# A change to a kernel

A Trainium2 kernel in raw Bass. Each change is traced through the code before it is run; then its result is given, and at the end why.

## The inputs

From the reference program:

~~~python
kernel_name = 'mk_gnn_preln_d1_gnn_r64_0878eb'
_drawn_inputs = setup_inputs
def setup_inputs(seed: int=0):
    np.random.seed(seed)
    _w = jnp.asarray
    def _rec_inputs():
        import jax
        import jax.numpy as jnp
        _gk = jax.random.key(seed)
        x = -0.000202 + 1 * jax.random.normal(jax.random.fold_in(_gk, 1), (100000, 64), jnp.float32)
        src = jax.random.randint(jax.random.fold_in(_gk, 2), (25000,), 0, 100000, jnp.int32)
        dst = jax.random.randint(jax.random.fold_in(_gk, 3), (25000,), 0, 100000, jnp.int32)
        _o = jnp.argsort(dst, stable=True)
        src = src[_o]
        dst = dst[_o]
        edge_attr_32 = 0.000189758 + 1.00013 * jax.random.normal(jax.random.fold_in(_gk, 11), (25000, 32), jnp.float32)
        return (x, src, dst, edge_attr_32)
    x, src, dst, edge_attr_32 = _rec_inputs()
    def _L0_gnn_setup():
        import jax, jax.numpy as jnp
        import numpy as np
        N_NODES = 100000
        N_EDGES = 25000
        NODE_F = 64
        EDGE_F = 32
        BN_EPS = 1e-05
        key = jax.random.key(seed)
        ks = jax.random.split(key, 8)
        in_dim = 2 * NODE_F + EDGE_F
        scale = 1.0 / np.sqrt(in_dim)
        return {'node_attrs': jax.random.normal(ks[0], (N_NODES, NODE_F), jnp.float32), 'edge_index': jax.random.randint(ks[1], (2, N_EDGES), 0, N_NODES, jnp.int64), 'edge_attrs': jax.random.normal(ks[2], (N_EDGES, EDGE_F), jnp.float32), 'W_f': jax.random.normal(ks[3], (in_dim, NODE_F), jnp.float32) * scale, 'b_f': jnp.zeros((NODE_F,), jnp.float32), 'W_s': jax.random.normal(ks[4], (in_dim, NODE_F), jnp.float32) * scale, 'b_s': jnp.zeros((NODE_F,), jnp.float32), 'gamma': jnp.ones((NODE_F,), jnp.float32), 'beta': jnp.zeros((NODE_F,), jnp.float32)}
    _L0_gnn_all = _L0_gnn_setup()
    _L0_gnn_in = {k: v for k, v in _L0_gnn_all.items() if k in ('W_f', 'b_f', 'W_s', 'b_s', 'gamma', 'beta')}
    del _L0_gnn_all
    return {'x': x, 'src': src, 'dst': dst, 'edge_attr_32': edge_attr_32, 'L0_gnn_W_f': _L0_gnn_in['W_f'], 'L0_gnn_b_f': _L0_gnn_in['b_f'], 'L0_gnn_W_s': _L0_gnn_in['W_s'], 'L0_gnn_b_s': _L0_gnn_in['b_s'], 'L0_gnn_gamma': _L0_gnn_in['gamma'], 'L0_gnn_beta': _L0_gnn_in['beta']}
def setup_inputs(seed=0):
    import zlib
    import numpy as np
    out = dict(_drawn_inputs(seed))
    spreads = {'L0_gnn_b_f': (0.0, 0.8),
     'L0_gnn_b_s': (0.0, 0.8),
     'L0_gnn_gamma': (1.0, 0.2),
     'L0_gnn_beta': (0.0, 0.1)}
    factors = {}
    for name, (base, spread) in spreads.items():
        noise = np.random.default_rng([zlib.crc32(name.encode()), seed]).standard_normal(out[name].shape)
        drawn = base * np.exp(spread * noise) if base else spread * noise
        out[name] = jnp.asarray(drawn.astype(out[name].dtype))
    for name, factor in factors.items():
        out[name] = (out[name] * factor).astype(out[name].dtype)
    return out
~~~

## The kernel

This version passes the check below. Parts that the changes do not touch are left out, as marked.

~~~python
from contextlib import ExitStack
import concourse.bass as bass
from concourse import mybir
F32 = mybir.dt.float32
BF16 = mybir.dt.bfloat16
I32 = mybir.dt.int32
ALU = mybir.AluOpType
ACT = mybir.ActivationFunctionType
AX = mybir.AxisListType
P = 128
NODES, EDGES, F, EF = 100000, 25000, 64, 32
EPS = 1e-5
TILES = 4
GATHERED = 2 * TILES
BULK = 16
ROWS = GATHERED + BULK
E_COLS = EDGES // P
E_REST = EDGES - P * E_COLS
ALL_TILES = E_COLS + 1
GROUPS = ALL_TILES // TILES
LAST = GROUPS - 1
N_ROWS = NODES // P
N_REST = NODES - P * N_ROWS
LAST_ROWS = N_ROWS - BULK * LAST
UNROLL = 6
ITERS = LAST // UNROLL
SKEW = 4
STEPS = GROUPS + SKEW
SLOTS = 3
G_SLOTS = 6
SPILL = 19
KEPT_ROWS = (GROUPS - SPILL) * BULK
ACC_FIRST = 8
CATCH_UP = (24, 32, 40)
ZERO_PARTS = 16
ZERO_EARLY = 5
DUMP = (TILES + 1) * P
# ... lines 38 to 40 left out
S_BLK = 32
K_BLK = 32
BLOCKS = [(r, min(S_BLK, SPILL * BULK - r)) for r in range(0, SPILL * BULK, S_BLK)]
SPILLED_BLOCKS = len(BLOCKS)
BLOCKS += [(r, min(K_BLK, N_ROWS - r)) for r in range(SPILL * BULK, N_ROWS, K_BLK)]
NB = len(BLOCKS)
M_BUFS = 9
SQ_ROWS = 20
SQ_BANKS = (4, 5, 6)
Y_ROWS = 32
BANK_ROWS = 8
PSUM_BANKS = 8
Y_FIRST = 4
Y_BLOCK = 12
Y_AHEAD = 2
SPLIT = 3
class Group:
    def __init__(self, it, off):
        self.it, self.off = it, off
    def back(self, n):
        return Group(self.it, self.off - n)
    @property
    def known(self):
        return isinstance(self.it, int)
    @property
    def n(self):
        return self.it * UNROLL + self.off
    def slot(self, ring):
        return self.off % ring
    def uses(self, ring):
        return self.it * (UNROLL // ring) + self.off // ring
    def exists(self):
        return not self.known or 0 <= self.n < GROUPS
    def nodes(self):
        return not self.known or SKEW <= self.n < STEPS
    @property
    def first_row(self):
        return 0 if self.exists() else GATHERED
    @property
    def end_row(self):
        return ROWS if self.nodes() else GATHERED
def wait_group(eng, sem, g, per=1):
    if not g.known or g.n >= 0:
        eng.wait_ge(sem, per * (g.n + 1) if per > 1 else g.n + 1)
def in_steps(g):
    return not g.known or 0 <= g.n < STEPS
def run_groups(eng, step, extra):
    for u in range(UNROLL):
        step(Group(0, u))
    with eng.Fori(1, ITERS) as it:
        for u in range(UNROLL):
            step(Group(it, u))
    for u in range(GROUPS - LAST + extra):
        step(Group(ITERS, u))
def build(nc, x, src, dst, ea, w_f, b_f, w_s, b_s, gamma, beta, out, msgs, y_spill):
    x_rows = x[0:P * N_ROWS, :].rearrange("(p r) f -> p r f", p=P)
    ea_tiles = ea[0:P * E_COLS, :].rearrange("(p t) f -> p t f", p=P)
    m_rows = msgs[0:P * N_ROWS, :].rearrange("(p r) f -> p r f", p=P)
    out_rows = out[0:P * N_ROWS, :].rearrange("(p r) f -> p r f", p=P)
    with ExitStack() as outer:
        def sem(name):
            return outer.enter_context(nc.semaphore(name))
        def keep(name, shape, dt=F32):
            return outer.enter_context(nc.sbuf_tensor(name, shape, dt))
        y_kept = keep("y_kept", [P, KEPT_ROWS, F])
        ones = keep("ones", [P, P])
        ident = keep("ident", [P, P])
# ... lines 108 to 114 left out
def stage_one(nc, sem, x, src, dst, ea, w_f, b_f, w_s, b_s, msgs, y_spill,
              x_rows, ea_tiles, m_rows, y_kept, ones, ident, eps_col, one_col, msg_sum):
    with ExitStack() as ctx:
        def sb(name, shape, dt=F32):
            return ctx.enter_context(nc.sbuf_tensor(name, shape, dt))
        def ps(name, shape):
            return ctx.enter_context(nc.psum_tensor(name, shape, F32))
# ... lines 122 to 219 left out
        X_LAST, EA_LAST = 2, 3
        block = ctx.enter_context(nc.Block(no_gpsimd_drain=True))
        @block.sync
        def _(sp):
# ... lines 224 to 240 left out
            def load_nodes(g):
                slot = g.slot(SLOTS)
                wait_group(sp, y_done, g.back(SLOTS))
                if g.known and g.n == STEPS - 1:
                    sp.dma_start(xn[:, slot, 0:LAST_ROWS, :],
                                 x_rows[:, BULK * LAST:N_ROWS, :]).then_inc(x_loaded[slot], 16)
                    sp.dma_start(xn[0:N_REST, slot, LAST_ROWS, :],
                                 x[P * N_ROWS:NODES, :]).then_inc(x_loaded[slot], 16)
                else:
                    sp.dma_start(xn[:, slot, :, :],
                                 x_rows[:, bass.ds((g.n - SKEW) * BULK, BULK), :]).then_inc(x_loaded[slot], 16)
# ... lines 252 to 264 left out
            def load(g):
                if g.nodes():
                    load_nodes(g)
                if g.exists():
                    load_edges(g)
            whole = N_ROWS // BULK * BULK
            def zero_table(u):
                n = whole // ZERO_PARTS
                sp.dma_start(m_rows[:, u * n:(u + 1) * n, :].rearrange("p (n r) f -> p n (r f)", r=BULK),
                              zeros[:, :].unsqueeze(1).to_broadcast([P, n // BULK, BULK * F])
                              ).then_inc(table_zeroed, 16)
                if u == ZERO_PARTS - 1:
                    sp.dma_start(m_rows[:, whole:N_ROWS, :],
                                  zeros[:, 0:(N_ROWS - whole) * F].rearrange("p (r f) -> p r f", f=F)
                                  ).then_inc(table_zeroed, 16)
                    over = (N_REST + DUMP) // 96
                    sp.dma_start(msgs[P * N_ROWS:NODES + DUMP, :].rearrange("(p r) f -> p (r f)", p=96),
                                  zeros[0:96, 0:over * F]).then_inc(table_zeroed, 16)
# ... lines 283 to 299 left out
        def _(pool):
            pool.sem_inc(slots_free, UNROLL - 1)
            pool.memset(ident[:, :], 0.0).then_inc(masks_set, 1)
            pool.memset(upto[:, :], 1.0).then_inc(masks_set, 1)
            pool.wait_ge(masks_set, 2)
            pool.affine_select(out=ident[:, :], in_=ident[:, :], compare_op=ALU.not_equal, fill=1.0,
                               base=0, pattern=[[-1, P]], channel_multiplier=1).then_inc(masks_made, 1)
            pool.affine_select(out=upto[:, :], in_=upto[:, :], compare_op=ALU.is_ge, fill=0.0,
                               base=0, pattern=[[-1, P]], channel_multiplier=1).then_inc(masks_made, 1)
            def gather(n, tiles):
                if n >= G_SLOTS:
                    pool.wait_ge(centred, n - G_SLOTS + 1)
                for j in tiles:
                    for c in range(2):
                        pool.indirect_dma_start(
                            xg[:, n % G_SLOTS, 2 * j + c, :], None, x,
                            bass.IndirectOffsetOnAxis(ap=ids[:, c, n * TILES + j:n * TILES + j + 1], axis=0),
                        ).then_inc(gathered[n % G_SLOTS], 16)
            def accumulate(n):
                pool.wait_ge(comb_copied, n + 1)
                pool.wait_ge(target_done, n + 1)
                if n:
                    pool.wait_ge(accumulated, 16 * TILES * n)
                pool.sem_inc(slots_free, 1)
                for j in range(TILES):
                    pool.indirect_dma_start(
                        msgs, bass.IndirectOffsetOnAxis(ap=target[:, n % UNROLL, j:j + 1], axis=0),
                        comb[:, n % UNROLL, j, :], None, compute_op=ALU.add,
                    ).then_inc(accumulated, 16)
            pool.wait_ge(ids_main, 32)
            behind = 0
            for n in range(GROUPS):
                if n == LAST:
                    pool.wait_ge(ids_rest, 64)
                gather(n, range(0, TILES // 2))
                if n in CATCH_UP:
                    accumulate(behind)
                    behind += 1
                gather(n, range(TILES // 2, TILES))
                if n == ACC_FIRST:
                    pool.wait_ge(table_zeroed, 16 * (ZERO_PARTS + 2))
                if n >= ACC_FIRST:
                    accumulate(behind)
                    behind += 1
            for n in range(behind, GROUPS):
                accumulate(n)
            pool.wait_ge(accumulated, 16 * ALL_TILES)
        @block.vector
        def _(dve):
# ... lines 349 to 380 left out
            def stage_sources(g):
                wait_group(dve, target_done, g.back(UNROLL))
                dve.tensor_copy(own_b[:, g.slot(UNROLL), :, :], src_b[:, :, bass.ds(g.n * TILES, TILES)])
                dve.tensor_copy(own[:, g.slot(UNROLL), :],
                                src_f[:, bass.ds(g.n * TILES, TILES)]).then_inc(own_staged, 1)
            def less_mean(g, rows, x_of):
                n = rows.stop - rows.start
                return dve.scalar_tensor_tensor(
                    out=xc[:, g.slot(2), rows, :], in0=row_sum[:, rows].unsqueeze(2).to_broadcast([P, n, F]),
                    scalar=-1.0 / F, in1=x_of, op0=ALU.mult, op1=ALU.add)
            def centre_nodes(g):
                slot, rows = g.slot(SLOTS), slice(GATHERED, ROWS)
                extra = 16 * (X_LAST - 1) if g.known and g.n == STEPS - 1 else 0
                dve.wait_ge(x_loaded[slot], 16 * (g.uses(SLOTS) - len(range(slot, SKEW, SLOTS))) + 16 + extra)
                wait_group(dve, centred, g.back(1))
                dve.tensor_reduce(row_sum[:, rows], xn[:, slot, :, :], AX.X, ALU.add).then_inc(nodes_summed, 1)
                wait_group(dve, nodes_summed, g.back(SKEW))
                wait_group(dve, y_done, g.back(2))
                ins = less_mean(g, rows, xn[:, slot, :, :])
                if not g.exists():
                    ins.then_inc(centred, 1)
            def centre_edges(g):
                slot, rows = g.slot(G_SLOTS), slice(0, GATHERED)
                dve.wait_ge(gathered[slot], 16 * GATHERED * g.uses(G_SLOTS) + 16 * GATHERED)
                wait_group(dve, centred, g.back(1))
                dve.tensor_reduce(row_sum[:, rows], xg[:, slot, :, :], AX.X, ALU.add).then_inc(edges_summed, 1)
                wait_group(dve, edges_summed, g)
                wait_group(dve, z_turned, g.back(2))
                less_mean(g, rows, xg[:, slot, :, :]).then_inc(centred, 1)
            def sum_squares(g):
                wait_group(dve, squared, g)
                wait_group(dve, lnv_done, g.back(1))
                rows = slice(g.first_row, g.end_row)
                dve.tensor_reduce(row_ssq[:, rows], sq[:, rows, :], AX.X, ALU.add).then_inc(ssq_done, 1)
            def count_not_later(g, b):
                if b == 0:
                    wait_group(dve, src_spread, g)
                    wait_group(dve, later_done, g.back(1))
                ins = dve.scalar_tensor_tensor(
                    out=not_later[:, b, :], in0=ps_src[:, b, :], scalar=own[:, g.slot(UNROLL), b:b + 1],
                    in1=upto[:, :], op0=ALU.is_equal, op1=ALU.mult, accum_out=no_later[:, b:b + 1])
                if b == TILES - 1:
                    ins.then_inc(not_later_done, 1)
# ... lines 424 to 438 left out
            def softplus(g):
                wait_group(dve, spl_done, g)
                wait_group(dve, msg_done, g.back(1))
                wait_group(dve, gate_done, g.back(1))
                dve.scalar_tensor_tensor(out=soft[:, :, :], in0=ps_v[g.slot(2)][:, :, :], scalar=0.0, in1=spl[:, :, :],
                                         op0=ALU.max, op1=ALU.add).then_inc(soft_done, 1)
            def normalise(g):
                wait_group(dve, rstd_done, g)
                rows = slice(g.first_row, g.end_row)
                h = xc[:, g.slot(2), rows, :]
                dve.scalar_tensor_tensor(out=h, in0=h, scalar=0.0,
                                         in1=row_rstd[:, rows].unsqueeze(2)
                                         .to_broadcast([P, g.end_row - g.first_row, F]),
                                         op0=ALU.max, op1=ALU.mult).then_inc(h_done, 1)
# ... lines 453 to 469 left out
            def message(g):
                wait_group(dve, gate_done, g)
                wait_group(dve, comb_done, g.back(1))
                dve.tensor_tensor(msg[:, :, :], gate[:, :, :], soft[:, :, F:2 * F], ALU.mult).then_inc(msg_done, 1)
# ... lines 474 to 499 left out
            dve.tensor_scalar(w_e[:, :, 0:F], w_e[:, :, 0:F], -1.0, None, ALU.mult)
            dve.tensor_scalar(b_row[:, 0:F], b_row[:, 0:F], -1.0, None, ALU.mult).then_inc(prep, 1)
            dve.memset(ones_r[:, :], 1.0)
            dve.wait_ge(prep, 8)
            for k in range(SPLIT):
                dve.tensor_copy(b_part[:, k, :], b_row[:, :] if k == 0 else b_left[:, k, :]).then_inc(prep, 1)
                dve.wait_ge(prep, 9 + 2 * k)
                if k < SPLIT - 1:
                    dve.tensor_tensor(b_left[:, k + 1, :], b_row[:, :] if k == 0 else b_left[:, k, :],
                                      b_part[:, k, :], ALU.subtract).then_inc(prep, 1)
                    dve.wait_ge(prep, 10 + 2 * k)
            for k in range(SPLIT):
# ... lines 512 to 531 left out
            dve.tensor_reduce(msg_sum[:, :], ps_sum[:, :, :].rearrange("p t f -> p f t"), AX.X,
                              ALU.add).then_inc(sum_kept, 1)
        @block.scalar
        def _(act):
# ... lines 536 to 544 left out
            def square(g):
                wait_group(act, centred, g)
                wait_group(act, ssq_done, g.back(1))
                rows = slice(g.first_row, g.end_row)
                act.activation(sq[:, rows, :], xc[:, g.slot(2), rows, :], ACT.Square).then_inc(squared, 1)
            def rstd(g):
                wait_group(act, ssq_done, g)
                wait_group(act, rstd_done, g.back(1))
                rows = slice(g.first_row, g.end_row)
                act.activation(row_lnv[:, rows], row_ssq[:, rows], ACT.Ln, bias=eps_col[:, 0:1],
                               scale=1.0 / F).then_inc(lnv_done, 1)
                wait_group(act, lnv_done, g)
                wait_group(act, h_done, g.back(1))
                act.activation(row_rstd[:, rows], row_lnv[:, rows], ACT.Exp, scale=-0.5).then_inc(rstd_done, 1)
            def gates(g):
                wait_group(act, soft_done, g)
                wait_group(act, msg_done, g.back(1))
                act.activation(gate[:, :, :], soft[:, :, 0:F], ACT.Exp, scale=-1.0).then_inc(gate_done, 1)
            def copy_turned(g):
                wait_group(act, ea_turned, g)
                wait_group(act, v_done, g.back(1))
                act.activation(ea_t[:, :], ps_e, ACT.Copy).then_inc(ea_copied, 1)
                wait_group(act, z_turned, g)
                act.activation(z_t[:, :, :], ps_z[:, :, :], ACT.Copy).then_inc(z_copied, 1)
            def softplus_log(g):
                wait_group(act, v_done, g)
                wait_group(act, soft_done, g.back(1))
                act.activation(spl[:, :, :], ps_v[g.slot(2)][:, :, :], ACT.Abs).then_inc(spl_steps, 1)
                act.wait_ge(spl_steps, 2 * g.n + 1)
                act.activation(spl[:, :, :], spl[:, :, :], ACT.Exp, scale=-1.0).then_inc(spl_steps, 1)
                act.wait_ge(spl_steps, 2 * g.n + 2)
                act.activation(spl[:, :, :], spl[:, :, :], ACT.Ln, bias=one_col[:, 0:1]).then_inc(spl_done, 1)
# ... lines 577 to 589 left out
            def copy_comb(g):
                wait_group(act, comb_done, g)
                wait_group(act, slots_free, g)
                act.activation(comb[:, g.slot(UNROLL), :, :], ps_c, ACT.Copy).then_inc(comb_copied, 1)
            def spill(g):
                wait_group(act, y_done, g)
                row = (g.n - SKEW) * BULK
                act.dma_start(y_spill[:, bass.ds(row, BULK), :],
                              y_kept[:, bass.ds(row, BULK), :]).then_inc(spilled, 16)
            def step(g, spills):
                if in_steps(g.back(1)):
# ... lines 601 to 628 left out
        def _(pe):
# ... lines 630 to 632 left out
            pe.matmul(ps_sum[:, :, :].rearrange("p t f -> p (t f)"), zeros[:, 0:P], zeros[:, 0:TILES * F], start=True, stop=True,
                      skip_group_check=True).then_inc(sum_started, 1)
            def turn_edges(g):
                extra = 16 * (EA_LAST - 1) if g.known and g.n == LAST else 0
                pe.wait_ge(ea_loaded[g.slot(SLOTS)], 16 * g.uses(SLOTS) + 16 + extra)
                wait_group(pe, ea_copied, g.back(1))
                wait_group(pe, comb_copied, g.back(2))
                pe.transpose(ps_e, eas[:, g.slot(SLOTS), :, :].rearrange("p t f -> p (t f)"),
                             ident[:, :]).then_inc(ea_turned, 1)
            def spread_sources(g):
                wait_group(pe, same_done, g.back(1))
                wait_group(pe, not_later_done, g.back(1))
                wait_group(pe, own_staged, g)
                for j in range(TILES):
                    for c in range(2):
                        ins = pe.matmul(ps_src[:, j, :], own_b[:, g.slot(UNROLL), c, j:j + 1].to_broadcast([P, P]),
                                        ident_b[:, :], start=(c == 0), stop=(c == 1))
                ins.then_inc(src_spread, 1)
            def turn_z(g):
                wait_group(pe, h_done, g)
                wait_group(pe, z_copied, g.back(1))
                for j in range(TILES):
                    ins = pe.transpose(ps_z[:, j, :],
                                       xc[:, g.slot(2), 2 * j:2 * j + 2, :].rearrange("p c f -> p (c f)"),
                                       ident[:, :])
                ins.then_inc(z_turned, 1)
            def products(g):
                wait_group(pe, soft_done, g.back(2))
                v = ps_v[g.slot(2)]
                wait_group(pe, ea_copied, g)
                wait_group(pe, z_copied, g)
                pe.matmul(v[:, :, :], ones_r[:, :], b_cast[:, :].unsqueeze(1).to_broadcast([SPLIT, TILES, 2 * F]),
                          start=True, stop=True)
                pe.matmul(v[:, :, :], ea_t[:, :], w_e[:, :, :], start=False, stop=True, skip_group_check=True)
                for j in range(TILES):
                    ins = pe.matmul(v[:, j, :], z_t[:, j, :], w_z[:, :], start=False, stop=True,
                                    skip_group_check=True)
                ins.then_inc(v_done, 1)
# ... lines 671 to 685 left out
            def step(g):
                if g.back(3).exists():
                    combine(g.back(3))
                if g.back(1).exists():
                    turn_z(g.back(1))
                    turn_edges(g.back(1))
                    products(g.back(1))
                    spread_sources(g.back(1))
            run_groups(pe, step, 3)
def stage_two(nc, sem, msgs, y_spill, gamma, beta, out, m_rows, out_rows, y_kept, ones, ident, eps_col, msg_sum):
    with ExitStack() as ctx:
        def sb(name, shape, dt=F32):
            return ctx.enter_context(nc.sbuf_tensor(name, shape, dt))
        m_buf = sb("m_buf", [P, M_BUFS, max(n for _, n in BLOCKS), F])
        m_rest = sb("m_rest", [N_REST, F])
        sq_acc = sb("sq_acc", [P, BANK_ROWS, F])
        sq_row = sb("sq_row", [P, F])
        gam = sb("gam", [P, F])
        bet = sb("bet", [P, F])
# ... lines 705 to 709 left out
        shift = sb("shift", [P, F])
        part = sb("part", [P, SPLIT, F], BF16)
        left = sb("left", [P, SPLIT, F])
        shift_row = sb("shift_row", [P, F], BF16)
        ones_b = sb("ones_b", [SPLIT, P], BF16)
        gram_diag = sb("gram_diag", [P, 2, F])
        ps_all = ctx.enter_context(nc.psum_tensor("ps_all", [P, 2 * Y_ROWS, F], F32))
        ps_sq = [ps_all[:, i * BANK_ROWS:(i + 1) * BANK_ROWS, :] for i in SQ_BANKS]
        last_bank = (PSUM_BANKS - 1) * BANK_ROWS
        ps_gram = ps_all[:, last_bank:last_bank + 2, :].rearrange("p r f -> p (r f)")
        ps_tot = ps_all[:, last_bank + 2, :]
        m_loaded = [sem(f"m_loaded{i}") for i in range(M_BUFS)]
        rest_loaded = sem("rest_loaded")
        affine_loaded = sem("affine_loaded")
        y_loaded = [sem(f"y_loaded{i}") for i in range(SPILLED_BLOCKS)]
        rows_squared = sem("rows_squared")
        acc_cleared = sem("acc_cleared")
        rows_added = sem("rows_added")
        acc_reduced = sem("acc_reduced")
        block_crossed = sem("block_crossed")
        diag_taken = sem("diag_taken")
        total_ready = sem("total_ready")
        var_ready = sem("var_ready")
        ln_ready = sem("ln_ready")
        rstd_ready = sem("rstd_ready")
        chain = sem("chain")
        shift_ready = sem("shift_ready")
        split_done = sem("split_done")
        scaled = sem("scaled")
        y_taken = sem("y_taken")
        y_summed = sem("y_summed")
        added = sem("added")
        rest_done = sem("rest_done")
        stored = [sem(f"stored{i}") for i in range(M_BUFS)]
        rest_stored = sem("rest_stored")
        def squared_rows(b):
            n = BLOCKS[b][1]
            return BANK_ROWS if b == NB - 1 else n * SQ_ROWS // S_BLK
        chunks = [(b, r, min(BANK_ROWS, squared_rows(b) - r)) for b in range(NB)
                  for r in range(0, squared_rows(b), BANK_ROWS)]
        def chunks_of(b):
            return len([c for c in chunks if c[0] <= b])
        held = list(range(NB - M_BUFS, NB))
        order = held + list(range(SPILLED_BLOCKS, NB - M_BUFS)) + list(range(SPILLED_BLOCKS))
        assert len(order) == NB
        rest_row = (LAST - SPILL) * BULK + LAST_ROWS
        def buf_of(i):
            return order[i] % M_BUFS if i < M_BUFS else order[i % M_BUFS] % M_BUFS
        def loads_of(i):
            b = buf_of(i)
            return len([k for k in range(NB) if k % M_BUFS == b]) + len(
                [k for k in range(M_BUFS, i + 1) if buf_of(k) == b])
        def stores_of(i):
            return len([k for k, _, _ in y_parts if k <= i and buf_of(k) == buf_of(i)])
        def y_of(b):
            n = BLOCKS[b][1]
            r0 = BLOCKS[b if b >= SPILLED_BLOCKS else order[takes[b]]][0] - SPILL * BULK
            return y_kept[:, r0:r0 + n, :]
        takes = {}
# ... lines 769 to 772 left out
        def part_rows(i):
            return {0: BANK_ROWS, 1: Y_ROWS // 2, NB - 2: BANK_ROWS, NB - 1: BANK_ROWS}.get(i, Y_ROWS)
        y_parts = [(i, r, min(part_rows(i), BLOCKS[b][1] - r)) for i, b in enumerate(order)
                   for r in range(0, BLOCKS[b][1], part_rows(i))]
        def sums_of(i):
            return len([k for k, _, _ in y_parts if k <= i])
        bank_of = []
        for _, _, n in y_parts:
            bank_of.append(sum((m + BANK_ROWS - 1) // BANK_ROWS for _, _, m in y_parts[:len(bank_of)]) % PSUM_BANKS)
            assert bank_of[-1] * BANK_ROWS + n <= PSUM_BANKS * BANK_ROWS
        def banks(k):
            return set(range(bank_of[k], bank_of[k] + (y_parts[k][2] + BANK_ROWS - 1) // BANK_ROWS))
        def ps_y(k):
            return ps_all[:, bank_of[k] * BANK_ROWS:bank_of[k] * BANK_ROWS + y_parts[k][2], :]
        def held_by(k):
            return max([j + 1 for j in range(k) if banks(j) & banks(k)], default=0)
        block = ctx.enter_context(nc.Block())
        @block.sync
        def _(sp):
            for b, (r0, n) in enumerate(BLOCKS):
                if b == M_BUFS:
                    sp.dma_start(m_rest[:, :], msgs[P * N_ROWS:NODES, :]).then_inc(rest_loaded, 16)
                    for to, row in ((gam, gamma), (bet, beta)):
                        sp.dma_start(to[:, :], row.rearrange("(a f) -> a f", a=1).to_broadcast([P, F])
                                     ).then_inc(affine_loaded, 16)
                if b >= M_BUFS:
                    sp.wait_ge(rows_squared, chunks_of(b - M_BUFS))
                    sp.wait_ge(block_crossed, b - M_BUFS + 1)
                sp.dma_start(m_buf[:, b % M_BUFS, 0:n, :], m_rows[:, r0:r0 + n, :]).then_inc(m_loaded[b % M_BUFS], 16)
            def load_y(b):
                r0, n = BLOCKS[b]
                sp.wait_ge(y_taken, sums_of(takes[b]))
                sp.dma_start(y_of(b), y_spill[:, r0:r0 + n, :]).then_inc(y_loaded[b], 16)
            for b in y_loads[:Y_AHEAD]:
                load_y(b)
            for i in range(M_BUFS, NB):
                r0, n = BLOCKS[order[i]]
                sp.wait_ge(stored[buf_of(i)], 16 * stores_of(i - M_BUFS))
                sp.dma_start(m_buf[:, buf_of(i), 0:n, :], m_rows[:, r0:r0 + n, :]).then_inc(m_loaded[buf_of(i)], 16)
                for b in y_loads[Y_AHEAD + i - M_BUFS:Y_AHEAD + i - M_BUFS + 1]:
                    load_y(b)
        @block.scalar
        def _(act):
            for k, (b, r, n) in enumerate(chunks):
                if k >= len(ps_sq):
                    act.wait_ge(rows_added, k - len(ps_sq) + 1)
                act.wait_ge(m_loaded[b % M_BUFS], 16 * (b // M_BUFS + 1))
                act.activation(ps_sq[k % len(ps_sq)][:, 0:n, :], m_buf[:, b % M_BUFS, r:r + n, :], ACT.Square
                               ).then_inc(rows_squared, 1)
            act.wait_ge(var_ready, 1)
            act.activation(lnv[:, :], var[:, :], ACT.Ln, bias=eps_col[:, 0:1]).then_inc(ln_ready, 1)
            act.wait_ge(ln_ready, 1)
            act.activation(var[:, :], lnv[:, :], ACT.Exp, scale=-0.5).then_inc(rstd_ready, 1)
            for k, (i, r, n) in enumerate(y_parts):
                r0 = BLOCKS[order[i]][0] + r
                act.wait_ge(added, k + 1)
                act.dma_start(out_rows[:, r0:r0 + n, :], m_buf[:, buf_of(i), r:r + n, :]).then_inc(stored[buf_of(i)], 16)
            act.wait_ge(rest_done, 3)
            act.dma_start(out[P * N_ROWS:NODES, :], m_rest[:, :]).then_inc(rest_stored, 16)
            for k in range(M_BUFS):
                last = max(i for i in range(NB) if buf_of(i) == k)
                act.wait_ge(stored[k], 16 * stores_of(last))
            act.wait_ge(rest_stored, 16)
        @block.tensor
        def _(pe):
            def add_rows(k):
                i, r, n = y_parts[k]
                for c in range(0, n, BANK_ROWS):
                    w = min(BANK_ROWS, n - c)
                    ins = pe.matmul(ps_y(k)[:, c:c + w, :], ident[:, :], y_of(order[i])[:, r + c:r + c + w, :],
                                    start=True, stop=False, skip_group_check=True)
                ins.then_inc(y_taken, 1)
            def add_shift(k):
                _, _, n = y_parts[k]
                for c in range(0, n, BANK_ROWS):
                    w = min(BANK_ROWS, n - c)
                    ins = pe.matmul(ps_y(k)[:, c:c + w, :], ones_b[:, :],
                                    shift_row[0:SPLIT, :].unsqueeze(1).to_broadcast([SPLIT, w, F]),
                                    start=False, stop=True, skip_group_check=True)
                ins.then_inc(y_summed, 1)
            def cross(rows, w, start):
                return pe.matmul(ps_gram[0:w, 0:w], rows, rows, start=start, stop=True, skip_group_check=True)
            for b in range(NB):
                pe.wait_ge(m_loaded[b % M_BUFS], 16 * (b // M_BUFS + 1))
                n = BLOCKS[b][1]
                for r in range(squared_rows(b), n, 2):
                    w = min(2, n - r)
                    ins = cross(m_buf[:, b % M_BUFS, r:r + w, :].rearrange("p r f -> p (r f)"), w * F,
                                b == 0 and r == squared_rows(0))
                ins.then_inc(block_crossed, 1)
                if b == M_BUFS:
                    pe.wait_ge(rest_loaded, 16)
                    cross(m_rest[:, :], F, False)
                if Y_BLOCK <= b < Y_BLOCK + Y_FIRST:
                    add_rows(b - Y_BLOCK)
            pe.wait_ge(acc_reduced, 1)
            pe.wait_ge(diag_taken, 1)
            pe.matmul(ps_tot, ones[:, :], sq_row[:, :], start=True, stop=False)
            for c in range(2):
                ins = pe.matmul(ps_tot, ones[:, :], gram_diag[:, c, :], start=False, stop=(c == 1))
            ins.then_inc(total_ready, 1)
            pe.wait_ge(rows_added, len(chunks))
            add_rows(Y_FIRST)
            pe.wait_ge(split_done, SPLIT)
            for k in range(Y_FIRST + 1):
                add_shift(k)
            for k in range(Y_FIRST + 1, len(y_parts)):
                b = order[y_parts[k][0]]
                if b < SPILLED_BLOCKS:
                    pe.wait_ge(y_loaded[b], 16)
                if held_by(k):
                    pe.wait_ge(added, held_by(k))
                add_rows(k)
                add_shift(k)
        @block.vector
        def _(dve):
            dve.memset(ones_b[:, :], 1.0)
            dve.memset(sq_acc[:, :, :], 0.0).then_inc(acc_cleared, 1)
            dve.tensor_scalar(mean[:, :], msg_sum[:, :], 1.0 / NODES, None, ALU.mult).then_inc(chain, 1)
            dve.wait_ge(chain, 1)
            dve.tensor_tensor(mean2[:, :], mean[:, :], mean[:, :], ALU.mult).then_inc(chain, 1)
            dve.wait_ge(acc_cleared, 1)
            for k, (_, _, n) in enumerate(chunks):
                dve.wait_ge(rows_squared, k + 1)
                if k:
                    dve.wait_ge(rows_added, k)
                dve.tensor_tensor(sq_acc[:, 0:n, :], sq_acc[:, 0:n, :], ps_sq[k % len(ps_sq)][:, 0:n, :],
                                  ALU.add).then_inc(rows_added, 1)
            dve.wait_ge(rows_added, len(chunks))
            dve.tensor_reduce(sq_row[:, :], sq_acc[:, :, :].rearrange("p r f -> p f r"), AX.X,
                              ALU.add).then_inc(acc_reduced, 1)
            dve.wait_ge(block_crossed, NB)
            dve.tensor_tensor(gram_diag[:, :, :].rearrange("p r f -> p (r f)"), ps_gram, ident[:, :],
                              ALU.mult).then_inc(diag_taken, 1)
            dve.wait_ge(chain, 2)
            dve.wait_ge(total_ready, 1)
            dve.scalar_tensor_tensor(out=var[:, :], in0=ps_tot, scalar=1.0 / NODES, in1=mean2[:, :],
                                     op0=ALU.mult, op1=ALU.subtract).then_inc(var_ready, 1)
            dve.wait_ge(rstd_ready, 1)
            dve.wait_ge(affine_loaded, 32)
            dve.tensor_tensor(scale[:, :], var[:, :], gam[:, :], ALU.mult).then_inc(chain, 1)
            dve.wait_ge(chain, 3)
            dve.tensor_tensor(mean2[:, :], mean[:, :], scale[:, :], ALU.mult).then_inc(chain, 1)
            dve.wait_ge(chain, 4)
            dve.tensor_tensor(shift[:, :], bet[:, :], mean2[:, :], ALU.subtract).then_inc(shift_ready, 1)
            dve.wait_ge(shift_ready, 1)
            for k in range(SPLIT):
                dve.tensor_copy(part[:, k, :], shift[:, :] if k == 0 else left[:, k, :]).then_inc(chain, 1)
                dve.wait_ge(chain, 5 + 2 * k)
                if k < SPLIT - 1:
                    dve.tensor_tensor(left[:, k + 1, :], shift[:, :] if k == 0 else left[:, k, :], part[:, k, :],
                                      ALU.subtract).then_inc(chain, 1)
                    dve.wait_ge(chain, 6 + 2 * k)
            for k in range(SPLIT):
                if k == 0:
                    ins = dve.tensor_scalar(shift_row[:, :], part[:, k, :], ident[:, k:k + 1], None, ALU.mult)
                else:
                    ins = dve.scalar_tensor_tensor(out=shift_row[:, :], in0=part[:, k, :], scalar=ident[:, k:k + 1],
                                                   in1=shift_row[:, :], op0=ALU.mult, op1=ALU.add)
                ins.then_inc(split_done, 1)
                dve.wait_ge(split_done, k + 1)
            for k, (i, r, n) in enumerate(y_parts):
                m = m_buf[:, buf_of(i), r:r + n, :]
                dve.wait_ge(m_loaded[buf_of(i)], 16 * loads_of(i))
                dve.tensor_tensor(m, m, scale[:, :].unsqueeze(1).to_broadcast([P, n, F]), ALU.mult).then_inc(scaled, 1)
                dve.wait_ge(scaled, k + 1)
                dve.wait_ge(y_summed, k + 1)
                dve.tensor_tensor(m, m, ps_y(k), ALU.add).then_inc(added, 1)
            dve.tensor_tensor(m_rest[:, :], m_rest[:, :], scale[0:N_REST, :], ALU.mult).then_inc(rest_done, 1)
            dve.wait_ge(rest_done, 1)
            dve.tensor_tensor(m_rest[:, :], m_rest[:, :], y_kept[0:N_REST, rest_row, :], ALU.add).then_inc(rest_done, 1)
            dve.wait_ge(rest_done, 2)
            dve.tensor_tensor(m_rest[:, :], m_rest[:, :], shift[0:N_REST, :], ALU.add).then_inc(rest_done, 1)
_INS = ["x", "src", "dst", "edge_attr_32", "L0_gnn_W_f", "L0_gnn_b_f", "L0_gnn_W_s", "L0_gnn_b_s",
        "L0_gnn_gamma", "L0_gnn_beta"]
def kernel(**inputs):
# ... lines 949 to 953 left out
    for name in _INS:
        a = _np.ascontiguousarray(inputs[name])
        arrays[f"in_{name}_dram"] = a
        args.append(nc.dram_tensor(f"in_{name}_dram", a.shape, mybir.dt.from_np(a.dtype), kind="ExternalInput").ap())
    out = nc.dram_tensor("out_dram", (NODES, F), F32, kind="ExternalOutput").ap()
    msgs = nc.dram_tensor("msgs_dram", (NODES + DUMP, F), F32, kind="Internal").ap()
    y_spill = nc.dram_tensor("y_spill_dram", (P, SPILL * BULK, F), F32, kind="Internal").ap()
# ... lines 961 to 964 left out
~~~

## The check

Each version is built for the chip and then run in the instruction-level simulator with its race detector on. The run must end, and the outputs must be finite and agree with the reference within bounds. A version can fail by a data race, a semaphore race, a deadlock, NaN or inf, wrong values, a read of memory that it has not written, or a refusal by the build. The simulator fills memory that was never written with NaN and refuses most reads of bytes that still belong to an earlier tile.

## Change 1, to the kernel above

~~~diff
--- before.py
+++ after.py
@@ -52,7 +52,10 @@
 PSUM_BANKS = 8
 Y_FIRST = 4
 Y_BLOCK = 12
-Y_AHEAD = 2
+Y_AHEAD = 3
+WHOLE_SHIFTS = 4
+TAIL_ROWS = 13
+TAIL_SQ = 5
 SPLIT = 3
 class Group:
     def __init__(self, it, off):
@@ -710,15 +713,19 @@
         shift = sb("shift", [P, F])
         part = sb("part", [P, SPLIT, F], BF16)
         left = sb("left", [P, SPLIT, F])
+        own_part = sb("own_part", [P, SPLIT, F], BF16)
         shift_row = sb("shift_row", [P, F], BF16)
         ones_b = sb("ones_b", [SPLIT, P], BF16)
         gram_diag = sb("gram_diag", [P, 2, F])
+        sq_tail = sb("sq_tail", [P, F])
+        blank = sb("blank", [SPLIT, BANK_ROWS, F], BF16)
         ps_all = ctx.enter_context(nc.psum_tensor("ps_all", [P, 2 * Y_ROWS, F], F32))
         ps_sq = [ps_all[:, i * BANK_ROWS:(i + 1) * BANK_ROWS, :] for i in SQ_BANKS]
         last_bank = (PSUM_BANKS - 1) * BANK_ROWS
         ps_gram = ps_all[:, last_bank:last_bank + 2, :].rearrange("p r f -> p (r f)")
         ps_tot = ps_all[:, last_bank + 2, :]
         m_loaded = [sem(f"m_loaded{i}") for i in range(M_BUFS)]
+        tail_loaded = sem("tail_loaded")
         rest_loaded = sem("rest_loaded")
         affine_loaded = sem("affine_loaded")
         y_loaded = [sem(f"y_loaded{i}") for i in range(SPILLED_BLOCKS)]
@@ -726,6 +733,9 @@
         acc_cleared = sem("acc_cleared")
         rows_added = sem("rows_added")
         acc_reduced = sem("acc_reduced")
+        tail_reduced = sem("tail_reduced")
+        blank_set = sem("blank_set")
+        banks_blank = sem("banks_blank")
         block_crossed = sem("block_crossed")
         diag_taken = sem("diag_taken")
         total_ready = sem("total_ready")
@@ -734,19 +744,23 @@
         rstd_ready = sem("rstd_ready")
         chain = sem("chain")
         shift_ready = sem("shift_ready")
+        split_steps = sem("split_steps")
         split_done = sem("split_done")
         scaled = sem("scaled")
-        y_taken = sem("y_taken")
+        y_copied = sem("y_copied")
         y_summed = sem("y_summed")
         added = sem("added")
         rest_done = sem("rest_done")
         stored = [sem(f"stored{i}") for i in range(M_BUFS)]
         rest_stored = sem("rest_stored")
-        def squared_rows(b):
+        tail_at = BLOCKS[-1][1] - TAIL_ROWS
+        def pieces(b):
             n = BLOCKS[b][1]
-            return BANK_ROWS if b == NB - 1 else n * SQ_ROWS // S_BLK
-        chunks = [(b, r, min(BANK_ROWS, squared_rows(b) - r)) for b in range(NB)
-                  for r in range(0, squared_rows(b), BANK_ROWS)]
+            if b == NB - 1:
+                return [(0, tail_at, BANK_ROWS), (tail_at, TAIL_ROWS, TAIL_SQ)]
+            return [(0, n, n * SQ_ROWS // S_BLK)]
+        chunks = [(b, r, min(BANK_ROWS, r0 + q - r)) for b in range(NB) for r0, _, q in pieces(b)
+                  for r in range(r0, r0 + q, BANK_ROWS)]
         def chunks_of(b):
             return len([c for c in chunks if c[0] <= b])
         held = list(range(NB - M_BUFS, NB))
@@ -789,19 +803,16 @@
         block = ctx.enter_context(nc.Block())
         @block.sync
         def _(sp):
-            for b, (r0, n) in enumerate(BLOCKS):
-                if b == M_BUFS:
-                    sp.dma_start(m_rest[:, :], msgs[P * N_ROWS:NODES, :]).then_inc(rest_loaded, 16)
-                    for to, row in ((gam, gamma), (bet, beta)):
-                        sp.dma_start(to[:, :], row.rearrange("(a f) -> a f", a=1).to_broadcast([P, F])
-                                     ).then_inc(affine_loaded, 16)
+            for b, (r0, _) in enumerate(BLOCKS):
                 if b >= M_BUFS:
                     sp.wait_ge(rows_squared, chunks_of(b - M_BUFS))
                     sp.wait_ge(block_crossed, b - M_BUFS + 1)
-                sp.dma_start(m_buf[:, b % M_BUFS, 0:n, :], m_rows[:, r0:r0 + n, :]).then_inc(m_loaded[b % M_BUFS], 16)
+                for r, n, _ in pieces(b):
+                    sp.dma_start(m_buf[:, b % M_BUFS, r:r + n, :], m_rows[:, r0 + r:r0 + r + n, :]
+                                 ).then_inc(tail_loaded if r else m_loaded[b % M_BUFS], 16)
             def load_y(b):
                 r0, n = BLOCKS[b]
-                sp.wait_ge(y_taken, sums_of(takes[b]))
+                sp.wait_ge(y_copied, sums_of(takes[b]))
                 sp.dma_start(y_of(b), y_spill[:, r0:r0 + n, :]).then_inc(y_loaded[b], 16)
             for b in y_loads[:Y_AHEAD]:
                 load_y(b)
@@ -813,20 +824,43 @@
                     load_y(b)
         @block.scalar
         def _(act):
+            act.dma_start(m_rest[:, :], msgs[P * N_ROWS:NODES, :]).then_inc(rest_loaded, 16)
+            for to, row in ((gam, gamma), (bet, beta)):
+                act.dma_start(to[:, :], row.rearrange("(a f) -> a f", a=1).to_broadcast([P, F])
+                              ).then_inc(affine_loaded, 16)
+            def copy_y(k):
+                i, r, n = y_parts[k]
+                if order[i] < SPILLED_BLOCKS:
+                    act.wait_ge(y_loaded[order[i]], 16)
+                act.activation(ps_y(k), y_of(order[i])[:, r:r + n, :], ACT.Copy).then_inc(y_copied, 1)
+            act.wait_ge(banks_blank, 1)
             for k, (b, r, n) in enumerate(chunks):
                 if k >= len(ps_sq):
                     act.wait_ge(rows_added, k - len(ps_sq) + 1)
                 act.wait_ge(m_loaded[b % M_BUFS], 16 * (b // M_BUFS + 1))
+                if b == NB - 1 and r >= tail_at:
+                    act.wait_ge(tail_loaded, 16)
                 act.activation(ps_sq[k % len(ps_sq)][:, 0:n, :], m_buf[:, b % M_BUFS, r:r + n, :], ACT.Square
                                ).then_inc(rows_squared, 1)
+                if k + 1 == chunks_of(b) and Y_BLOCK <= b < Y_BLOCK + Y_FIRST:
+                    copy_y(b - Y_BLOCK)
             act.wait_ge(var_ready, 1)
             act.activation(lnv[:, :], var[:, :], ACT.Ln, bias=eps_col[:, 0:1]).then_inc(ln_ready, 1)
             act.wait_ge(ln_ready, 1)
             act.activation(var[:, :], lnv[:, :], ACT.Exp, scale=-0.5).then_inc(rstd_ready, 1)
-            for k, (i, r, n) in enumerate(y_parts):
-                r0 = BLOCKS[order[i]][0] + r
-                act.wait_ge(added, k + 1)
-                act.dma_start(out_rows[:, r0:r0 + n, :], m_buf[:, buf_of(i), r:r + n, :]).then_inc(stored[buf_of(i)], 16)
+            copied = Y_FIRST
+            for k in range(-1, len(y_parts)):
+                if k >= 0:
+                    i, r, n = y_parts[k]
+                    r0 = BLOCKS[order[i]][0] + r
+                    act.wait_ge(added, k + 1)
+                    act.dma_start(out_rows[:, r0:r0 + n, :], m_buf[:, buf_of(i), r:r + n, :]
+                                  ).then_inc(stored[buf_of(i)], 16)
+                while copied < len(y_parts) and held_by(copied) <= k + 1:
+                    if max(banks(copied)) == PSUM_BANKS - 1 and not held_by(copied):
+                        act.wait_ge(banks_blank, 2)
+                    copy_y(copied)
+                    copied += 1
             act.wait_ge(rest_done, 3)
             act.dma_start(out[P * N_ROWS:NODES, :], m_rest[:, :]).then_inc(rest_stored, 16)
             for k in range(M_BUFS):
@@ -835,72 +869,98 @@
             act.wait_ge(rest_stored, 16)
         @block.tensor
         def _(pe):
-            def add_rows(k):
-                i, r, n = y_parts[k]
+            def clear(bank):
+                return pe.matmul(ps_all[:, bank * BANK_ROWS:(bank + 1) * BANK_ROWS, :], ones_b[:, :], blank[:, :, :],
+                                 start=True, stop=True, skip_group_check=True)
+            def add_shift(k):
+                _, _, n = y_parts[k]
+                pe.wait_ge(y_copied, k + 1)
                 for c in range(0, n, BANK_ROWS):
                     w = min(BANK_ROWS, n - c)
-                    ins = pe.matmul(ps_y(k)[:, c:c + w, :], ident[:, :], y_of(order[i])[:, r + c:r + c + w, :],
-                                    start=True, stop=False, skip_group_check=True)
-                ins.then_inc(y_taken, 1)
-            def add_shift(k):
-                _, _, n = y_parts[k]
-                for c in range(0, n, BANK_ROWS):
-                    w = min(BANK_ROWS, n - c)
-                    ins = pe.matmul(ps_y(k)[:, c:c + w, :], ones_b[:, :],
-                                    shift_row[0:SPLIT, :].unsqueeze(1).to_broadcast([SPLIT, w, F]),
-                                    start=False, stop=True, skip_group_check=True)
+                    if k < WHOLE_SHIFTS:
+                        ins = pe.matmul(ps_y(k)[:, c:c + w, :], ones[0:1, :],
+                                        shift[0:1, :].unsqueeze(1).to_broadcast([1, w, F]),
+                                        start=False, stop=True, skip_group_check=True)
+                    else:
+                        ins = pe.matmul(ps_y(k)[:, c:c + w, :], ones_b[:, :],
+                                        shift_row[0:SPLIT, :].unsqueeze(1).to_broadcast([SPLIT, w, F]),
+                                        start=False, stop=True, skip_group_check=True)
                 ins.then_inc(y_summed, 1)
             def cross(rows, w, start):
                 return pe.matmul(ps_gram[0:w, 0:w], rows, rows, start=start, stop=True, skip_group_check=True)
+            pe.wait_ge(blank_set, 1)
+            for bank in range(PSUM_BANKS - 1):
+                ins = clear(bank)
+            ins.then_inc(banks_blank, 1)
+            begun = False
             for b in range(NB):
                 pe.wait_ge(m_loaded[b % M_BUFS], 16 * (b // M_BUFS + 1))
-                n = BLOCKS[b][1]
-                for r in range(squared_rows(b), n, 2):
-                    w = min(2, n - r)
-                    ins = cross(m_buf[:, b % M_BUFS, r:r + w, :].rearrange("p r f -> p (r f)"), w * F,
-                                b == 0 and r == squared_rows(0))
+                for r0, n, q in pieces(b):
+                    if r0:
+                        pe.wait_ge(tail_loaded, 16)
+                    for r in range(r0 + q, r0 + n, 2):
+                        w = min(2, r0 + n - r)
+                        ins = cross(m_buf[:, b % M_BUFS, r:r + w, :].rearrange("p r f -> p (r f)"), w * F, not begun)
+                        begun = True
                 ins.then_inc(block_crossed, 1)
                 if b == M_BUFS:
                     pe.wait_ge(rest_loaded, 16)
                     cross(m_rest[:, :], F, False)
-                if Y_BLOCK <= b < Y_BLOCK + Y_FIRST:
-                    add_rows(b - Y_BLOCK)
             pe.wait_ge(acc_reduced, 1)
+            pe.wait_ge(tail_reduced, 1)
             pe.wait_ge(diag_taken, 1)
             pe.matmul(ps_tot, ones[:, :], sq_row[:, :], start=True, stop=False)
+            pe.matmul(ps_tot, ones[:, :], sq_tail[:, :], start=False, stop=False)
             for c in range(2):
                 ins = pe.matmul(ps_tot, ones[:, :], gram_diag[:, c, :], start=False, stop=(c == 1))
             ins.then_inc(total_ready, 1)
-            pe.wait_ge(rows_added, len(chunks))
-            add_rows(Y_FIRST)
-            pe.wait_ge(split_done, SPLIT)
-            for k in range(Y_FIRST + 1):
+            pe.wait_ge(var_ready, 1)
+            clear(PSUM_BANKS - 1).then_inc(banks_blank, 1)
+            pe.wait_ge(shift_ready, 1)
+            for k in range(len(y_parts)):
+                if k == WHOLE_SHIFTS:
+                    pe.wait_ge(split_done, 1)
                 add_shift(k)
-            for k in range(Y_FIRST + 1, len(y_parts)):
-                b = order[y_parts[k][0]]
-                if b < SPILLED_BLOCKS:
-                    pe.wait_ge(y_loaded[b], 16)
-                if held_by(k):
-                    pe.wait_ge(added, held_by(k))
-                add_rows(k)
-                add_shift(k)
+        @block.gpsimd
+        def _(pool):
+            pool.wait_ge(shift_ready, 1)
+            for k in range(SPLIT):
+                pool.tensor_copy(part[:, k, :], shift[:, :] if k == 0 else left[:, k, :]).then_inc(split_steps, 1)
+                pool.wait_ge(split_steps, 1 + 2 * k)
+                if k < SPLIT - 1:
+                    pool.tensor_tensor(left[:, k + 1, :], shift[:, :] if k == 0 else left[:, k, :], part[:, k, :],
+                                       ALU.subtract).then_inc(split_steps, 1)
+                    pool.wait_ge(split_steps, 2 + 2 * k)
+            for k in range(SPLIT):
+                pool.tensor_scalar(own_part[:, k, :], part[:, k, :], ident[:, k:k + 1], None, ALU.mult
+                                   ).then_inc(split_steps, 1)
+            pool.wait_ge(split_steps, 3 * SPLIT - 1)
+            pool.tensor_tensor(own_part[:, 0, :], own_part[:, 0, :], own_part[:, 1, :], ALU.add).then_inc(split_steps, 1)
+            pool.wait_ge(split_steps, 3 * SPLIT)
+            pool.tensor_tensor(shift_row[:, :], own_part[:, 0, :], own_part[:, 2, :], ALU.add).then_inc(split_done, 1)
         @block.vector
         def _(dve):
-            dve.memset(ones_b[:, :], 1.0)
+            dve.memset(blank[:, :, :], 0.0)
+            dve.memset(ones_b[:, :], 1.0).then_inc(blank_set, 1)
             dve.memset(sq_acc[:, :, :], 0.0).then_inc(acc_cleared, 1)
             dve.tensor_scalar(mean[:, :], msg_sum[:, :], 1.0 / NODES, None, ALU.mult).then_inc(chain, 1)
             dve.wait_ge(chain, 1)
             dve.tensor_tensor(mean2[:, :], mean[:, :], mean[:, :], ALU.mult).then_inc(chain, 1)
             dve.wait_ge(acc_cleared, 1)
-            for k, (_, _, n) in enumerate(chunks):
+            last = len(chunks) - 1
+            for k, (_, _, n) in enumerate(chunks[:last]):
                 dve.wait_ge(rows_squared, k + 1)
                 if k:
                     dve.wait_ge(rows_added, k)
                 dve.tensor_tensor(sq_acc[:, 0:n, :], sq_acc[:, 0:n, :], ps_sq[k % len(ps_sq)][:, 0:n, :],
                                   ALU.add).then_inc(rows_added, 1)
-            dve.wait_ge(rows_added, len(chunks))
+            dve.wait_ge(rows_added, last)
             dve.tensor_reduce(sq_row[:, :], sq_acc[:, :, :].rearrange("p r f -> p f r"), AX.X,
                               ALU.add).then_inc(acc_reduced, 1)
+            dve.wait_ge(rows_squared, last + 1)
+            n = chunks[last][2]
+            dve.tensor_reduce(sq_tail[:, :], ps_sq[last % len(ps_sq)][:, 0:n, :].rearrange("p r f -> p f r"), AX.X,
+                              ALU.add).then_inc(tail_reduced, 1)
             dve.wait_ge(block_crossed, NB)
             dve.tensor_tensor(gram_diag[:, :, :].rearrange("p r f -> p (r f)"), ps_gram, ident[:, :],
                               ALU.mult).then_inc(diag_taken, 1)
@@ -915,22 +975,6 @@
             dve.tensor_tensor(mean2[:, :], mean[:, :], scale[:, :], ALU.mult).then_inc(chain, 1)
             dve.wait_ge(chain, 4)
             dve.tensor_tensor(shift[:, :], bet[:, :], mean2[:, :], ALU.subtract).then_inc(shift_ready, 1)
-            dve.wait_ge(shift_ready, 1)
-            for k in range(SPLIT):
-                dve.tensor_copy(part[:, k, :], shift[:, :] if k == 0 else left[:, k, :]).then_inc(chain, 1)
-                dve.wait_ge(chain, 5 + 2 * k)
-                if k < SPLIT - 1:
-                    dve.tensor_tensor(left[:, k + 1, :], shift[:, :] if k == 0 else left[:, k, :], part[:, k, :],
-                                      ALU.subtract).then_inc(chain, 1)
-                    dve.wait_ge(chain, 6 + 2 * k)
-            for k in range(SPLIT):
-                if k == 0:
-                    ins = dve.tensor_scalar(shift_row[:, :], part[:, k, :], ident[:, k:k + 1], None, ALU.mult)
-                else:
-                    ins = dve.scalar_tensor_tensor(out=shift_row[:, :], in0=part[:, k, :], scalar=ident[:, k:k + 1],
-                                                   in1=shift_row[:, :], op0=ALU.mult, op1=ALU.add)
-                ins.then_inc(split_done, 1)
-                dve.wait_ge(split_done, k + 1)
             for k, (i, r, n) in enumerate(y_parts):
                 m = m_buf[:, buf_of(i), r:r + n, :]
                 dve.wait_ge(m_loaded[buf_of(i)], 16 * loads_of(i))
~~~

### Trace

1. Hunks in order.
- Constants: `Y_AHEAD` 3, `WHOLE_SHIFTS` 4, `TAIL_ROWS` 13, `TAIL_SQ` 5.
- New SBUF tensors `own_part`, `sq_tail`, `blank`; new semaphores `tail_loaded`, `tail_reduced`, `blank_set`, `banks_blank`, `split_steps`; `y_copied` replaces `y_taken`.
- `pieces(b)` replaces `squared_rows`; `chunks` is rebuilt.
- SP: `m_rest`, `gam`, `bet` loads leave; block loads go by piece; `load_y` waits on `y_copied`.
- ACT: takes those loads; `copy_y` writes y into `ps_y(k)`; copies interleave with stores.
- PE: `add_rows` removed; `clear(bank)` added; `add_shift` has an fp32 form; `sq_tail` joins `ps_tot`.
- Pool: new block builds `shift_row`.
- DVE: `blank` memset; last chunk reduced apart into `sq_tail`; split removed.

2. Numbers. N_ROWS = 781, N_REST = 32. Spilled rows 304: nine blocks of 32 and one of 16, SPILLED_BLOCKS = 10. Rows 304..780 = 477: fourteen of 32 and one of 29. NB = 25. `tail_at` = 16. `pieces(24)` = [(0,16,8),(16,13,5)]. Chunks: 3 per 32-row block (8,8,4), 2 for block 9 (8,2), 2 for block 24 ((0,8),(16,5)): 23·3+2+2 = 73, indices 0..72, `last` = 72. Cross rows of block 24: 8..15 and 21..28; squares 0..7 and 16..20. All 29 rows are counted once.

3. Parts and banks. `order` = 16..24, 10..15, 0..9. i=0: four parts of 8, k=0..3, banks 0,1,2,3. i=1: two parts of 16, k=4 banks {4,5}, k=5 banks {6,7}. k=6 (i=2, 32 rows) banks 0..3; k=7 banks 4..7. `held_by`: 0 for k=0..5, 4 for k=6, 6 for k=7. `ps_sq` is banks 4,5,6; `ps_gram` and `ps_tot` are in bank 7.

4. Tail load. The second piece has r=16 and raises `tail_loaded`; the first raises `m_loaded[6]`, so its count stays one per block and `16 * (b // M_BUFS + 1)` = 48 holds. ACT waits `tail_loaded` for chunk 72, PE under `if r0:`. DVE's later scaling of block 24 follows `block_crossed >= 25`, which lies behind PE's tail wait. Closed.

5. Do the clears read written bytes? `blank_set` rides on the `ones_b` memset only, after `dve.memset(blank...)` on the same queue. The Trainium skill (PSUM — Partial Sum Buffer) calls the VectorE queue strict FIFO, which speaks of issue; completion of the first memset is only implied by that. This is a small doubt. Each clear writes 8·64 = 512 fp32, one bank, from bf16 operands with K=3: legal. ACT waits `banks_blank >= 1` before its first PSUM write.

6. Written-bits. `clear` has start=True and writes the whole bank on 128 partitions, so all bits end set. The same skill page says ScalarE writes leave the bits alone and a matmul without the first flag adds where the bit is set. So `add_shift` adds onto the copied y. Bank 7 has its bits cleared by the start of `ps_tot`, and is cleared again after `pe.wait_ge(var_ready, 1)`. On reuse the start=False shifts keep the bits set. Values hold.

7. Early copies. `copy_y(0..3)` fire after the last chunk of blocks 12..15 into banks 0..3, reading `y_kept` rows of block 16, written in stage one. Nothing else uses those banks until `add_shift`, which waits `y_copied >= k+1`. No conflict.

8. The late copy loop, trip k=-1. `copied` = 4, `held_by(4)` = 0 <= 0, `max(banks(4))` = 5, not 7, so no `banks_blank` wait; `copy_y(4)` writes banks 4 and 5. The removed `pe.wait_ge(rows_added, len(chunks))` used to guard this write. Are DVE's reads of the square banks done? Chunk 72 uses `ps_sq[72 % 3]` = bank 4, read by the `sq_tail` reduce; chunk 70 uses bank 5, chunk 71 bank 6. ACT has passed `act.wait_ge(var_ready, 1)`. The `var` instruction ran behind `total_ready`, which PE raised after `acc_reduced` and `tail_reduced`; the `sq_row` reduce ran behind `dve.wait_ge(rows_added, last)`. The chain covers every read. ACT's own squares into these banks are covered too, through `rows_squared`. Then `copied` = 5: max bank 7, `held_by` 0, wait `banks_blank >= 2`; PE gives it after `var_ready`, with no dependence on later ACT work. `copied` = 6 has `held_by` 4 > 0 and the loop stops.

9. Bank 7 reads. `gram_diag` is read before `diag_taken`, which PE awaits before `ps_tot`: that read is DVE's of `ps_gram`, in the `gram_diag` multiply. `cross(m_rest)` at b=9 precedes later matmuls that raise `block_crossed`; the Trainium skill (TensorE: Matmul & The Clock Gate) says matmuls end in program order. The clear of bank 7 waits `var_ready`, raised by the reader of `ps_tot`. Closed.

10. Later trips. Trip k=3 waits `added >= 4`, stores, then `copy_y(6)` into banks 0..3, whose DVE reads are parts 0..3. Trip k=5 releases `copy_y(7)`. Since `held_by(j) <= j`, part j is copied at trip `held_by(j)-1 <= j-1`, before `added >= j+1` is awaited. The i=8 block (29 rows) still takes four banks. DVE reads `ps_y(k)` after `y_summed >= k+1`. While PE shifts part k, ACT may copy only parts with disjoint banks, since an overlapping part needs `added >= k+1`.

11. Deadlock through SP? `copy_y` of a spilled block waits `y_loaded`; `load_y` waits `y_copied >= sums_of(takes[b])`. The lines defining `takes` and `y_loads` are left out. With `Y_AHEAD` = 3 the first three loads stand ahead of the reload of i=9, which waits `stored` of i=0; if they take early entries of `order`, ACT copies those without SP. Spilled parts start at i=15, six reloads later. The printed lines show no cycle. `load_y` overwrites `y_kept` rows whose reader is now ACT, and `y_copied` counts in part order. Closed.

12. The fp32 shift. `ones[0:1, :]` and `shift[0:1, :]` are both fp32, start at partition 0, K=1; `shift` is the same on every partition, as `ps_tot` comes from `ones`. PE waits `shift_ready`. Output is one bank, one row tile. Stage two read `ones` whole already.

13. Pool counts. Copies and subtracts raise 1..5 with waits 1,2,3,4,5. Three `tensor_scalar` bring 8 = 3·3−1; the add brings 9 = 3·3; then `split_done` = 1, awaited at k=4. All operands are SBUF. Each partition has at most one nonzero term, so bf16 sums are exact. `ident` as fp32 pointer scalar is written in stage one.

14. DVE neighbours. The removed block took `dve.wait_ge(shift_ready, 1)`. DVE reads `shift[0:N_REST]` at the end, after `y_summed` waits that lie behind PE's `shift_ready` wait. `scale` is behind `chain >= 3`; chain counts 1..4 are unchanged. `rows_added` ends at 72; ACT's highest wait is 70. `m_rest` reaches DVE behind PE's `rest_loaded` wait.

15. Weighing. No step reached a certain fault. The riskiest new access is `copy_y(4)` writing banks 4 and 5 without a direct wait on DVE's reads; `act.wait_ge(var_ready, 1)` closes it through `total_ready` and `tail_reduced`. Smaller doubts are the unsignalled `blank` memset and start=False accumulation onto ScalarE data. The version should pass.

Verdict before the run: it passes the check (chance of passing: 72 in 100).

### Result

The version passed the check. It also gave the right result on a Trainium2 chip.

## Why change 1 passed

A near version failed with a data race:

~~~text
PsumBankConflict: PSUM bank conflict (core 0): PE WRITE(ps_all) and the earlier DVE READ(ps_all) both use PSUM bank 7, partitions 0-31, and nothing orders them: the earlier instruction is DVE instruction #1199 and engine PE is only synchronized with DVE instructions through #1197.
Prior Instruction I-6592 : DVE TensorTensor wait:S[block_crossed]>=25 out=[dt.float32@gram_diag_set:[[128, 128], [1, 128]]] in=[dt.float32@ps_all_set+3584:[[4096, 128], [1, 128]], dt.float32@ident_set:[[128, 128], [1, 128]]] op=AluOpType.mult  update:S[diag_taken]++1
[cut]
~~~

From that version to this one:

~~~diff
--- before.py
+++ after.py
@@ -908,8 +908,8 @@
                     cross(m_rest[:, :], F, False)
             pe.wait_ge(acc_reduced, 1)
+            pe.wait_ge(tail_reduced, 1)
+            pe.wait_ge(diag_taken, 1)
             pe.matmul(ps_tot, ones[:, :], sq_row[:, :], start=True, stop=False)
-            pe.wait_ge(tail_reduced, 1)
             pe.matmul(ps_tot, ones[:, :], sq_tail[:, :], start=False, stop=False)
-            pe.wait_ge(diag_taken, 1)
             for c in range(2):
                 ins = pe.matmul(ps_tot, ones[:, :], gram_diag[:, c, :], start=False, stop=(c == 1))
~~~

The tightest place is PSUM bank 7, which holds both `ps_gram` and `ps_tot`: `last_bank` = 56 rows, `ps_gram` at rows 56 and 57, `ps_tot` at row 58. The message's `ps_all_set+3584` is 56·64, the start of `ps_gram`. DVE reads it in the `gram_diag` multiply, which raises `diag_taken`. PE writes other columns of that bank in `pe.matmul(ps_tot, ones[:, :], sq_row[:, :], start=True, stop=False)`.

The Trainium skill (PSUM — Partial Sum Buffer) says two engines on one bank and quadrant collide even at different addresses, so the guard goes by bank. `pe.wait_ge(diag_taken, 1)` ahead of the first `ps_tot` matmul is that guard, and it stood there before the change too.

The near version put that wait after the `sq_row` and `sq_tail` matmuls. The message names the DVE read, I-6592; the PE instruction is cut. PE was synchronized only through DVE #1197 and the read is #1199. Two places back in DVE's compute order stands the `sq_row` reduce (`acc_reduced`), so the writer is likely the `sq_row` matmul, not the `sq_tail` one. Moving `tail_reduced` alone would not cover #1199 (not run). The later `clear(PSUM_BANKS - 1)` is held the same way by `pe.wait_ge(var_ready, 1)`.

The trace in hindsight. Step 9 closed the risk that the near run exposes: "`gram_diag` is read before `diag_taken`, which PE awaits before `ps_tot`". Step 15 ranked `copy_y(4)` as riskiest instead; step 8's chain through `var_ready` holds.

Step 11 rested on left-out lines (`takes`, `y_loads`); the run ending shows no cycle with `Y_AHEAD` = 3. Step 12 leaned partly on earlier use of `ones`; the build accepted the fp32 K=1 matmul. The race detector accepted the `blank` memset without its own increment (step 5), and one right chip result fits that without proving the ordering. Accumulation onto ScalarE-written y after `clear` (step 6) gave right values on the chip.

To carry over. When several views share one PSUM tensor, work out each view's bank, and check that the first matmul into each view stands behind a wait that covers every other engine's earlier read or write of that bank, even where the columns differ.
